# A change to a kernel

A Trainium2 kernel in Tile for eight cores. Each change is traced through the code before it is run; then its result is given, and at the end why.

## The inputs

From the reference program:

~~~python
kernel_name = 'mk_flamingo_gated_d1_seqx_r2_9a1a53'
~~~

The reference program's inputs, by name, type and shape, before any split over the cores:

~~~text
x: bfloat16 [8, 512, 512]
ctx_1024: bfloat16 [8, 512, 512]
g_xattn: bfloat16 [1]
g_ffn: bfloat16 [1]
L0_xattn_w_sim: bfloat16 [1536]
L0_xattn_b_sim: bfloat16 [1]
L0_xattn_W_qv: bfloat16 [2048, 512]
L0_xattn_b_qv: bfloat16 [512]
L0_ffn_Wq: bfloat16 [512, 512]
L0_ffn_Wk: bfloat16 [512, 512]
L0_ffn_Ws: bfloat16 [512, 40]
L0_ffn_Wd: bfloat16 [512, 40]
L0_ffn_Wv: bfloat16 [5, 512, 64]
L0_ffn_Wo: bfloat16 [5, 64, 512]
~~~

## The kernel

This version passes the check below.

~~~python
import concourse.bass as bass
import concourse.tile as tile
from concourse import mybir
from concourse.libnrt import get_dma_mask_from_physical, logical_to_physical_core_id, PhysicalAddress
from concourse.masks import make_identity
BF = mybir.dt.bfloat16
F32 = mybir.dt.float32
ALU = mybir.AluOpType
ACTF = mybir.ActivationFunctionType
AX = mybir.AxisListType
ENG = mybir.EngineType
NT, D, H, E_, DH = 4, 512, 8, 5, 64
SHIFT = 35.0
R_LO, R_HI = 4e-31, 1e26
GROUPS = ((0,), (1,), (2,), (3,))
HALF, DEPTH, PARTS, VPOOL, FNA = (2, 3), (2, 2, 2, 1), (), (0, 1), ()
ORDER = """
J3/a JE3:A J0/t H00/s J1/t JE0:A J2/a H01 H10/t JE1:V H02 JE2:V H11 H12 JM3 X20 JM2 JM0 JM1 LB0
H20/s SQ0 H21 LG0 X21 H22 LB1 XN0 SQ1 X22 LG1 TR0/a XT0 H30/t H31 XV0/s LB2 XN1 TR1/a SQ2 H32 XC0
XT1 LG2 XN2 XV1/s TR2/a XC1 GL0:V X23 GL1:V XT2 K1/s XV2/a @late LB3 SQ3 XC2 LG3 GT0 K0/t Q0/s GL2:A
VG0 XN3 TR3/t KE0:A KE1:A QE0:A XT3 Q1/t S00 GT2 XV3/a S01 QE1:A E00 S10 XC3 VG2 VM0 VF0:G VG1 E01
VM2 GL3:A GT3 VM1 VM3 E10 VF1:V K3/t KE3:A S11 K2/t E11 VG3 S03 VF2:G Q2/t E03 KE2:A QE2:A S13 E13
VF3:V Q3/a S02 S12 E02 E12 QE3:V S211 PV01/a E211 RS01 PV00/a AN01:V S210 MO01:G RS00 S200 PO01
PV10/t PV11/a MO00:V PG01 AN00:A E210 RS10 CR0:G S201 E200 CS0/t PV21/a PO00 AN10:A RS11 PG00 RS21
MO10:G CR1:G E201 AN11:A MO11:G MO21:G PG10 S310 OA0/t CF0 CT0:A PG11 E310 CS1/t PO10 PV20/a CF1
AN21:A RS20 CR2:G OB0/t S311 AN20:A PO11 FN0 S300 GD0 E311 PO21 OA1/t MO20:G CS2/a PV31/a RS31 CF2
CT1:A E300 PO20 OB1/t SD0 PG20 PG21 FN1 S301 MO31:G AN31:A E301 PG31 GD1 OA2/a SD1 CT2:A PV30/a RS30
PO31 AN30:A CR3:G MO30:G W2 PO30 PG30 OB2/a FN2 GD2 OA3/t CS3/a W2 CT3:A OB30/a CF3 FN30 W2 OB31/s
GD3 FN31 SD2 SD3
"""
def input_shard_spec():
    b = ("core_a", "core_b", "hbm")
    return {"x": (b, None, None), "ctx_1024": (b, None, None)}
def kernel(tc, ins, outs):
    nc = tc.nc
    out = outs[0]
    x, ctx = ins["x"], ins["ctx_1024"]
    with (
        tc.sbuf_pool(name="const", bufs=1) as cp,
        tc.sbuf_pool(name="work", bufs=2) as wp,
        tc.sbuf_pool(name="stat", bufs=4) as sp,
        tc.psum_pool(name="pst", bufs=2) as pst,
        tc.psum_pool(name="psa", bufs=2) as psa,
    ):
        early = tc.sbuf_pool(name="early", bufs=1)
        ep = early.__enter__()
        x_sb = ep.tile([128, NT, D], BF, name="x_sb")
        c_sb = ep.tile([128, NT, D], BF, name="c_sb")
        x_v = x[0].rearrange("(p n) d -> p n d", n=NT)
        c_v = ctx[0].rearrange("(p n) d -> p n d", n=NT)
        wrow = ep.tile([12, 128], BF, name="wrow")
        bqb = ep.tile([128, D], BF, name="bqb")
        gg = cp.tile([128, 2], BF, name="gg")
        for t, v in ((x_sb, x_v), (c_sb, c_v)):
            for n in range(0, NT, 2):
                nc.sync.dma_start(t[:, n], v[:, n])
                nc.scalar.dma_start(t[:, n + 1], v[:, n + 1])
        nc.sync.dma_start(wrow[:], ins["L0_xattn_w_sim"].rearrange("(c p) -> c p", p=128))
        nc.sync.dma_start(gg[:, 0:1], ins["g_xattn"].rearrange("(o d) -> o d", o=1).broadcast_to([128, 1]))
        wqv = ep.tile([128, 4, NT, D], BF, name="wqv")
        wqv_src = ins["L0_xattn_W_qv"].rearrange("(a c p) d -> a p c d", a=4, p=128)
        nc.sync.dma_start(wqv[:, 0], wqv_src[0])
        nc.sync.dma_start(bqb[:], ins["L0_xattn_b_qv"].rearrange("(o d) -> o d", o=1).broadcast_to([128, D]))
        nc.sync.dma_start(gg[:, 1:2], ins["g_ffn"].rearrange("(o d) -> o d", o=1).broadcast_to([128, 1]))
        for a in (3, 1, 2):
            nc.sync.dma_start(wqv[:, a], wqv_src[a])
        wv = cp.tile([128, NT, 400], BF, name="wv")
        for c in range(NT):
            nc.sync.dma_start(
                wv[:, c, 0:320].rearrange("p (e k) -> p e k", e=E_),
                ins["L0_ffn_Wv"][:, c * 128 : (c + 1) * 128, :].rearrange("e p k -> p e k"),
            )
        nc.sync.dma_start(wv[:, :, 320:360], ins["L0_ffn_Ws"].rearrange("(c p) g -> p c g", p=128))
        nc.sync.dma_start(wv[:, :, 360:400], ins["L0_ffn_Wd"].rearrange("(c p) g -> p c g", p=128))
        wqk = cp.tile([128, 2, NT, D], BF, name="wqk")
        nc.sync.dma_start(wqk[:, 0], ins["L0_ffn_Wq"].rearrange("(c p) d -> p c d", p=128))
        nc.sync.dma_start(wqk[:, 1], ins["L0_ffn_Wk"].rearrange("(c p) d -> p c d", p=128))
        wo = cp.tile([128, 3, D], BF, name="wo")
        wo_src = ins["L0_ffn_Wo"].rearrange("e k d -> (e k) d")
        nc.sync.dma_start(wo[:, 0:2, :], wo_src[0:256].rearrange("(c p) d -> p c d", p=128))
        nc.sync.dma_start(wo[0:64, 2, :], wo_src[256:320])
        warm = cp.tile([128, D], BF, name="warm")
        idf = cp.tile([128, 128], F32, name="idf")
        ident = cp.tile([128, 128], BF, name="ident")
        ones_r = cp.tile([1, 128], F32, name="ones_r")
        ones_b = cp.tile([128, 128], BF, name="ones_b")
        v_sb = cp.tile([128, NT, H, 65], BF, name="v_sb")
        mhalf = cp.tile([128, 1], F32, name="mhalf")
        nshift = cp.tile([128, 1], F32, name="nshift")
        dummy = cp.tile([128, 1], F32, name="dummy")
        wcol = cp.tile([128, 12], F32, name="wcol")
        w1b = cp.tile([128, 4], BF, name="w1b")
        e_sb = ep.tile([128, NT, D], BF, name="e_sb")
        eT = ep.tile([128, NT, D], BF, name="eT")
        cT = ep.tile([128, NT, D], BF, name="cT")
        epT = ep.tile([128, NT, D], BF, name="epT")
        tg = cp.tile([128, 2], F32, name="tg")
        tbq = ep.tile([128, D], F32, name="tbq")
        w1s = ep.tile([128, NT, D], BF, name="w1s")
        w4s = ep.tile([128, NT, D], BF, name="w4s")
        w14 = w4s
        nm = cp.tile([128, NT], F32, name="nm")
        pT = ep.tile([128, NT, NT, 128], BF, name="pT")
        hqT = cT
        ehT = epT
        x2 = cp.tile([128, NT, D], F32, name="x2")
        xnT = cp.tile([128, NT, 4, 128], BF, name="xnT")
        qk = cp.tile([128, NT, 2, 4, 128], BF, name="qk")
        mask_o = cp.tile([128, NT, H, E_, 2], BF, name="mask_o")
        fin = cp.tile([128, NT, D], BF, name="fin")
        rsall = cp.tile([128, NT, H], F32, name="rsall")
        flag = cp.tile([1, len(GROUPS)], mybir.dt.int32, name="flag")
        pTx = cp.tile([128, NT, NT, H, 128], BF, name="pTx")
        def sl(it):
            return slice(it * 128, (it + 1) * 128)
        with tc.manual_schedule(engines={ENG.PE, ENG.Activation, ENG.DVE, ENG.Pool}):
            nc.vector.memset(warm[:], 0)
            make_identity(nc, idf[:])
            nc.vector.memset(mhalf[:], -0.5)
            nc.vector.memset(nshift[:], -SHIFT)
            nc.scalar.activation(dummy[:], mhalf[:], ACTF.Exp)
            nc.vector.memset(ones_r[:], 1.0)
            nc.vector.memset(ones_b[:], 1.0)
            nc.vector.memset(v_sb[:, :, :, 64:65], 1.0)
            nc.vector.tensor_copy(ident[:], idf[:])
            def warmup(n):
                for _ in range(n):
                    nc.tensor.matmul(wm[:], warm[:, 0:128], warm[:])
            wm = psa.tile([128, D], F32, name="wm", tag="a")
            warmup(9)
            def bn(src):
                st = sp.tile([128, 6], F32, name="st")
                nc.vector.bn_stats(st[:], src)
                return st
            def rstd(mv, n):
                rs = sp.tile([128, n], F32, name="rs")
                nc.gpsimd.tensor_scalar(rs[:], mv[:, :, 1], 1e-5, None, ALU.add)
                nc.gpsimd.tensor_tensor(rs[:], rs[:], mhalf[:, 0:1].to_broadcast([128, n]), ALU.pow)
                return rs
            def aggr(st):
                mv = sp.tile([128, 1, 2], F32, name="mv")
                nc.vector.bn_aggr(mv[:, 0], st[:])
                return mv[:, 0], rstd(mv, 1)
            def apply(it, mv, rs):
                n = it % 2
                nc.vector.tensor_scalar(
                    e_sb[:, it, :], x_sb[:, it, :], mv[:, n, 0:1], rs[:, n : n + 1], ALU.subtract, ALU.mult
                )
            mva = sp.tile([128, 2, 2], F32, name="mva")
            mvb = sp.tile([128, 2, 2], F32, name="mvb")
            b0 = bn(x_sb[:, 0, :])
            b1 = bn(x_sb[:, 1, :])
            nc.vector.bn_aggr(mva[:, 0], b0[:])
            b2 = bn(x_sb[:, 2, :])
            nc.vector.bn_aggr(mva[:, 1], b1[:])
            rsa = rstd(mva, 2)
            b3 = bn(x_sb[:, 3, :])
            nc.vector.bn_aggr(mvb[:, 0], b2[:])
            nc.vector.bn_aggr(mvb[:, 1], b3[:])
            rsb = rstd(mvb, 2)
            apply(0, mva, rsa)
            apply(1, mva, rsa)
            apply(2, mvb, rsb)
            apply(3, mvb, rsb)
            with tc.psum_pool(name="psE", bufs=4) as psE:
                wm = psE.tile([128, D], F32, name="wm2", tag="s")
                for it in range(NT):
                    tag, pool = ("t", pst) if it < 2 else ("a", psa)
                    pt = pool.tile([128, 4, 128], BF, name="ptc", tag=tag)
                    for c in range(4):
                        nc.tensor.transpose(pt[:, c, :], c_sb[:, it, c * 128 : (c + 1) * 128], ident[:])
                    nc.scalar.copy(cT[:, :, sl(it)], pt[:])
                    warmup(1)
                warmup(2)
                wps = psE.tile([128, 12], BF, name="wps", tag="s")
                nc.tensor.transpose(wps[:], wrow[:], ident[0:12, 0:12])
                nc.scalar.copy(wcol[:], wps[:])
                nc.scalar.copy(w1b[:], wps[:, 0:4])
                nc.scalar.activation(tg[:, 0:1], gg[:, 0:1], ACTF.Tanh)
                sims = []
                def sim_tile(it, cs):
                    if cs[0] == 0:
                        st_ = psE.tile([128, D], F32, name="sim", tag="s")
                        sims.append(st_)
                    for c in cs:
                        nc.tensor.matmul(sims[it][:], epT[:, c, sl(it)], cT[:, c, :], start=c == 0, stop=c == NT - 1)
                pts = []
                for c in range(NT):
                    tag, pool = ("t", pst) if c < 2 else ("a", psa)
                    pt = pool.tile([128, NT, 128], BF, name="pte", tag=tag)
                    pts.append(pt)
                    for it in range(NT):
                        nc.tensor.transpose(pt[:, it, :], e_sb[:, it, c * 128 : (c + 1) * 128], ident[:])
                    if c % 2 == 0:
                        nc.vector.tensor_scalar(
                            epT[:, c, :], pt[:], wcol[:, 8 + c : 9 + c], wcol[:, 4 + c : 5 + c], ALU.mult, ALU.add
                        )
                    else:
                        nc.scalar.activation(
                            epT[:, c, :], pt[:], ACTF.Identity, scale=wcol[:, 8 + c : 9 + c], bias=wcol[:, 4 + c : 5 + c]
                        )
                for it in range(NT):
                    sim_tile(it, (0,))
                for it in range(NT):
                    sim_tile(it, (1, 2, 3))
                for c in range(2):
                    nc.vector.tensor_copy(eT[:, c, :], pts[c][:])
                    nc.scalar.copy(eT[:, 2 + c, :], pts[2 + c][:])
                for c in range(NT):
                    nc.gpsimd.tensor_scalar(w1s[:, c, :], wqv[:, 0, c, :], tg[:, 0:1], None, ALU.mult)
                nc.gpsimd.tensor_scalar(tbq[:], bqb[:], tg[:, 0:1], None, ALU.mult)
                for it in (0, 1):
                    nc.gpsimd.tensor_tensor(x2[:, it, :], x_sb[:, it, :], tbq[:], ALU.add)
                e1 = psa.tile([128, NT], F32, name="e1", tag="a")
                for it in range(NT):
                    for c in range(NT):
                        nc.tensor.matmul(
                            e1[:, it : it + 1], eT[:, c, sl(it)], w1b[:, c : c + 1], start=c == 0, stop=c == NT - 1
                        )
                wm = psa.tile([128, D], F32, name="wm", tag="a")
                ps, ss, rcs, dgs = {}, {}, {}, {}
                def mx(it):
                    nc.vector.tensor_reduce(nm[:, it : it + 1], sims[it][:], AX.X, ALU.max, negate=True)
                def ex(it):
                    ps[it] = wp.tile([128, D], BF, name="p", bufs=4)
                    ss[it] = sp.tile([128, 1], F32, name="s")
                    nc.scalar.activation(ps[it][:], sims[it][:], ACTF.Exp, bias=nm[:, it : it + 1], accum_out=ss[it][:])
                def rc(it):
                    rcs[it] = sp.tile([128, 1], F32, name="r")
                    nc.vector.reciprocal(rcs[it][:], ss[it][:])
                def dg(it):
                    dgs[it] = wp.tile([128, 128], BF, name="dg")
                    nc.vector.tensor_scalar(dgs[it][:], ident[:], rcs[it][:], None, ALU.mult)
                def ptr(it):
                    tag, pool = ("t", pst) if it < 2 else ("s", psE)
                    pt = pool.tile([128, 4, 128], F32, name="ptp", tag=tag)
                    for c in range(4):
                        nc.tensor.matmul(pt[:, c, :], ps[it][:, c * 128 : (c + 1) * 128], dgs[it][:])
                    return pt
                for it in range(3):
                    mx(it)
                    ex(it)
                rc(0)
                dg(0)
                mx(3)
                ex(3)
                pt0 = ptr(0)
                warmup(1)
                nc.scalar.copy(pT[:, 0], pt0[:])
                rc(1)
                rc(2)
                dg(1)
                pt1 = ptr(1)
                dg(2)
                pt2 = ptr(2)
                z = cp.tile([128, NT], F32, name="z")
                nc.vector.tensor_tensor(z[:], e1[:], nm[:], ALU.subtract)
                rc(3)
                zm = cp.tile([128, 1], F32, name="zm")
                nc.vector.tensor_reduce(zm[:], z[:], AX.X, ALU.max)
                dg(3)
                zr = psa.tile([1, 128], F32, name="zr", tag="a")
                nc.tensor.matmul(zr[:], zm[:], idf[:])
                nc.vector.tensor_copy(pT[:, 1], pt1[:])
                pt3 = ptr(3)
                nc.scalar.copy(pT[:, 2], pt2[:])
                zx = cp.tile([1, 1], F32, name="zx")
                nc.vector.tensor_reduce(zx[:], zr[:], AX.X, ALU.max, negate=True)
                zb = psa.tile([128, 1], F32, name="zb", tag="a")
                nc.vector.tensor_copy(pT[:, 3], pt3[:])
                def hq_mm(hq, dc, hf):
                    for jt in range(NT):
                        nc.tensor.matmul(
                            hq[:], c_sb[:, jt, dc * 128 : (dc + 1) * 128], pT[:, 2 * hf : 2 * hf + 2, jt, :],
                            start=jt == 0, stop=jt == NT - 1,
                        )
                def hq_out(hq, dc, hf, e):
                    dst, src = hqT[:, dc, hf * 256 : hf * 256 + 256], hq[:].rearrange("p a b -> p (a b)")
                    if e == "A":
                        nc.scalar.activation(dst, src, ACTF.Identity, scale=tg[:, 0:1])
                    else:
                        nc.vector.tensor_scalar(dst, src, tg[:, 0:1], None, ALU.mult)
                def hq_first(dc):
                    hq = psE.tile([128, 2, 128], F32, name="hq", tag="s")
                    hq_mm(hq, dc, 0)
                    hq_out(hq, dc, 0, "A")
                def eh(dc, hf):
                    hs = slice(hf * 256, hf * 256 + 256)
                    nc.vector.tensor_tensor(ehT[:, dc, hs], eT[:, dc, hs], hqT[:, dc, hs], ALU.mult)
                hq_first(0)
                hq_first(1)
                nc.tensor.matmul(zb[:], ones_r[:], zx[:])
                nz = cp.tile([128, 1], F32, name="nz")
                nc.vector.tensor_copy(nz[:], zb[:])
                u = cp.tile([128, NT], BF, name="u")
                nc.scalar.activation(u[:], z[:], ACTF.Exp, bias=nz[:])
                hq_first(2)
                hb = psa.tile([128, 5], F32, name="hb", tag="a")
                for it in range(NT):
                    nc.tensor.matmul(hb[:, 4:5], ones_b[:], u[:, it : it + 1], start=it == 0, stop=it == NT - 1)
                for dc in range(NT):
                    for it in range(NT):
                        nc.tensor.matmul(
                            hb[:, dc : dc + 1], e_sb[:, it, dc * 128 : (dc + 1) * 128], u[:, it : it + 1],
                            start=it == 0, stop=it == NT - 1,
                        )
                rt = cp.tile([128, 1], F32, name="rt")
                nc.vector.reciprocal(rt[:], hb[:, 4:5])
                hcb = cp.tile([128, NT], F32, name="hcb")
                nc.vector.tensor_scalar(hcb[:], hb[:, 0:4], rt[:], tg[:, 0:1], ALU.mult, ALU.mult)
                eh(0, 0)
                eh(1, 0)
                hq_first(3)
                for c in (2, 3, 0, 1):
                    nc.vector.tensor_scalar(w4s[:, c, :], wqv[:, 3, c, :], hcb[:, c : c + 1], None, ALU.mult)
                    if c >= 2:
                        nc.gpsimd.tensor_tensor(w14[:, c, :], w4s[:, c, :], w1s[:, c, :], ALU.add)
                eh(2, 0)
                eh(3, 0)
                for c in (0, 1):
                    nc.vector.tensor_tensor(w14[:, c, :], w4s[:, c, :], w1s[:, c, :], ALU.add)
                for it in (2, 3):
                    nc.gpsimd.tensor_tensor(x2[:, it, :], x_sb[:, it, :], tbq[:], ALU.add)
                nc.scalar.activation(tg[:, 1:2], gg[:, 1:2], ACTF.Tanh)
            with tc.psum_pool(name="pss", bufs=2) as pss:
                hcqs, xns, lns, xvs, gls, wves, prs, pss_, pds = {}, {}, {}, {}, {}, {}, {}, {}, {}
                grp = {0: (0, 0, 2), 1: (0, 1, 2), 2: (2, 0, 1), 3: (3, 0, 1)}
                def copy(e, dst, src):
                    if e == "A":
                        nc.scalar.copy(dst, src)
                    else:
                        nc.vector.tensor_copy(dst, src)
                def psum(tag, shape, dt, name):
                    pool, tg_ = {"t": (pst, "t"), "a": (psa, "a"), "s": (pss, "sc")}[tag]
                    return pool.tile(shape, dt, name=name, tag=tg_)
                def vg(e):
                    return nc.vector if e == "V" else nc.gpsimd
                def u_W(n, _, e):
                    wm = psum("s", [128, D], F32, "wm")
                    for _ in range(n):
                        nc.tensor.matmul(wm[:], warm[:, 0:128], warm[:])
                def u_J(dc, _, e, t):
                    pss_["j", dc] = hq = psum(t, [128, 2, 128], F32, "hq")
                    hq_mm(hq, dc, 1)
                def u_JE(dc, _, e):
                    hq_out(pss_["j", dc], dc, 1, e)
                def u_JM(dc, _, e):
                    eh(dc, 1)
                def u_H(it, gi, e, t=None):
                    src, w = ((hqT, wqv[:, 1]), (ehT, wqv[:, 2]), (eT, w14))[gi]
                    if gi == 0:
                        hcqs[it] = psum(t, [128, D], F32, "hcq")
                    for c in range(NT):
                        nc.tensor.matmul(
                            hcqs[it][:], src[:, c, sl(it)], w[:, c, :], start=gi == 0 and c == 0, stop=gi == 2 and c == NT - 1
                        )
                def u_X2(it, _, e):
                    sm = sp.tile([128, 1], F32, name="sm")
                    nc.vector.scalar_tensor_tensor(
                        x2[:, it, :], hcqs[it][:], 0.0, x2[:, it, :], ALU.add, ALU.add, accum_out=sm[:]
                    )
                    lns[it] = sm
                def u_LB(it, _, e):
                    ng = sp.tile([128, 1], F32, name="ng")
                    nc.gpsimd.tensor_scalar(ng[:], lns[it][:], -1.0 / D, None, ALU.mult)
                    lns[it] = ng
                def u_SQ(it, _, e):
                    xns[it] = wp.tile([128, D], BF, name="xn", bufs=4)
                    ss = sp.tile([128, 1], F32, name="ssq")
                    nc.scalar.activation(xns[it][:], x2[:, it, :], ACTF.Square, bias=lns[it][:], accum_out=ss[:])
                    lns[it] = lns[it], ss
                def u_LG(it, _, e):
                    ng, ss = lns[it]
                    rs = sp.tile([128, 1], F32, name="rs2")
                    nc.gpsimd.tensor_scalar(rs[:], ss[:], 1.0 / D, 1e-5, ALU.mult, ALU.add)
                    nc.gpsimd.tensor_tensor(rs[:], rs[:], mhalf[:], ALU.pow)
                    nc.gpsimd.tensor_tensor(ng[:], ng[:], rs[:], ALU.mult)
                    lns[it] = ng, rs
                def u_XN(it, _, e):
                    nb, rs = lns[it]
                    nc.scalar.activation(xns[it][:], x2[:, it, :], ACTF.Identity, bias=nb[:], scale=rs[:])
                xhl = {}
                def u_XH(it, _, e):
                    xhl[it] = cp.tile([128, 2, D], BF, name=f"xhl{it}")
                    if e == "A":
                        nc.scalar.copy(xhl[it][:, 0], x2[:, it, :])
                    else:
                        nc.gpsimd.tensor_copy(xhl[it][:, 0], x2[:, it, :])
                def u_XL(it, _, e):
                    nc.gpsimd.tensor_tensor(xhl[it][:, 1], x2[:, it, :], xhl[it][:, 0], ALU.subtract)
                def u_TR(it, _, e, t):
                    pss_["tr", it] = pt = psum(t, [128, 4, 128], BF, "ptx")
                    for c in range(4):
                        nc.tensor.transpose(pt[:, c, :], xns[it][:, c * 128 : (c + 1) * 128], ident[:])
                def u_XT(it, _, e):
                    nc.scalar.copy(xnT[:, it], pss_["tr", it][:])
                def u_XV(it, _, e, t):
                    pss_["xv", it] = pv = psum(t, [128, 400], F32, "pv")
                    for c in range(NT):
                        nc.tensor.matmul(pv[:], xnT[:, it, c, :], wv[:, c, :], start=c == 0, stop=c == NT - 1)
                def gl_of(it):
                    g, n, ng = grp[it]
                    if g not in gls:
                        gls[g] = (
                            wp.tile([128, ng, 16, E_], F32, name="gl", tag=f"gl{ng}"),
                            wp.tile([128, ng, 8, E_], F32, name="th", tag=f"th{ng}"),
                        )
                    return gls[g][0][:, n], gls[g][1][:, n]
                def u_XC(it, _, e):
                    pv = pss_["xv", it]
                    gl, th = gl_of(it)
                    xvs[it] = wp.tile([128, 320], BF, name="xv", bufs=4)
                    nc.scalar.activation(xvs[it][:], pv[:, 0:320], ACTF.Copy, scale=0.5)
                    nc.scalar.activation(th, pv[:, 320:360].rearrange("p (g e) -> p g e", e=E_), ACTF.Tanh, scale=0.5)
                def u_GL(it, _, e):
                    gl, th = gl_of(it)
                    copy(e or "V", gl, pss_["xv", it][:, 320:400].rearrange("p (g e) -> p g e", e=E_))
                def u_GT(g, _, e):
                    gl, th = gls[g]
                    ng = grp[g][2]
                    m1 = wp.tile([128, ng, 16], F32, name="m1", tag=f"m1{ng}")
                    nc.vector.tensor_reduce(m1[:], gl[:], AX.X, ALU.max)
                    eq = wp.tile([128, ng, 16, E_], F32, name="eq", tag=f"eq{ng}")
                    nc.vector.tensor_tensor(
                        eq[:], gl[:], m1[:].unsqueeze(3).to_broadcast([128, ng, 16, E_]), ALU.is_ge
                    )
                    nc.vector.scalar_tensor_tensor(eq[:], eq[:], -1e30, gl[:], ALU.mult, ALU.add)
                    m2 = wp.tile([128, ng, 16], F32, name="m2", tag=f"m2{ng}")
                    nc.vector.tensor_reduce(m2[:], eq[:], AX.X, ALU.max)
                    mk = wp.tile([128, ng, 8, E_], F32, name="mk", tag=f"mk{ng}")
                    nc.vector.tensor_tensor(
                        mk[:], gl[:, :, 0:8, :], m2[:, :, 0:8].unsqueeze(3).to_broadcast([128, ng, 8, E_]), ALU.is_ge
                    )
                    wves[g] = wve = wp.tile([128, 8 * ng, E_, 2], BF, name="wve", tag=f"wve{ng}")
                    nc.vector.scalar_tensor_tensor(
                        wve[:],
                        th[:].rearrange("p t h e -> p (t h) e").unsqueeze(3).to_broadcast([128, 8 * ng, E_, 2]),
                        1.0,
                        mk[:].rearrange("p t h e -> p (t h) e").unsqueeze(3).to_broadcast([128, 8 * ng, E_, 2]),
                        ALU.add, ALU.mult,
                    )
                    for n in range(ng):
                        nc.vector.tensor_tensor(
                            mask_o[:, g + n],
                            gl[:, n, 8:16, :].unsqueeze(3).to_broadcast([128, 8, E_, 2]),
                            m2[:, n, 8:16].unsqueeze(2).unsqueeze(3).to_broadcast([128, 8, E_, 2]),
                            ALU.is_ge,
                        )
                def vprod(eng, it, lo, hi):
                    if it not in prs:
                        prs[it] = wp.tile([128, E_, 8, DH], BF, name="pr", bufs=4)
                    ne = hi - lo
                    wve, h0 = wves[grp[it][0]], grp[it][1] * 8
                    eng.tensor_tensor(
                        prs[it][:, lo:hi].rearrange("p e h (a b) -> p e h a b", b=2),
                        xvs[it][:, lo * 64 : hi * 64].rearrange("p (e a b) -> p e a b", e=ne, b=2).unsqueeze(2).to_broadcast([128, ne, 8, 32, 2]),
                        wve[:, h0 : h0 + 8, lo:hi, :].rearrange("p h e b -> p e h b").unsqueeze(3).to_broadcast([128, ne, 8, 32, 2]),
                        ALU.mult,
                    )
                def u_VG(it, _, e):
                    if it in VPOOL:
                        vprod(nc.gpsimd, it, 3, 5)
                        nc.gpsimd.tensor_tensor(prs[it][:, 4], prs[it][:, 3], prs[it][:, 4], ALU.add)
                    else:
                        vprod(nc.gpsimd, it, 4, 5)
                def u_VM(it, _, e):
                    vprod(nc.vector, it, 0, 3 if it in VPOOL else 4)
                    pr = prs[it]
                    if it in VPOOL:
                        nc.vector.tensor_tensor(pr[:, 1], pr[:, 1], pr[:, 2], ALU.add)
                    else:
                        nc.vector.tensor_tensor(pr[:, 0:2], pr[:, 0:2], pr[:, 2:4], ALU.add)
                    nc.vector.tensor_tensor(pr[:, 0], pr[:, 0], pr[:, 1], ALU.add)
                def u_VF(it, _, e):
                    vg(e).tensor_tensor(v_sb[:, it, :, 0:64], prs[it][:, 0], prs[it][:, 4], ALU.add)
                def qk_mm(it, a, t):
                    pss_["qk"[a], it] = pq = psum(t, [128, 4, 128], F32, "pq")
                    for hp in range(4):
                        for c in range(NT):
                            nc.tensor.matmul(
                                pq[:, hp, :], wqk[:, a, c, hp * 128 : (hp + 1) * 128], xnT[:, it, c, :],
                                start=c == 0, stop=c == NT - 1,
                            )
                def u_Q(it, _, e, t):
                    qk_mm(it, 0, t)
                def u_K(it, _, e, t):
                    qk_mm(it, 1, t)
                def u_QE(it, _, e):
                    copy(e, qk[:, it, 0], pss_["q", it][:])
                def u_KE(it, _, e):
                    copy(e, qk[:, it, 1], pss_["k", it][:])
                pTv = pTx[:].rearrange("p i j (hp par) n -> p i j par hp n", par=2)
                pTh = pTx[:].rearrange("p i j h n -> p i (j h n)").rearrange("p i (a j h n) -> p i a j h n", a=2, j=NT, h=4)
                def prob(it, jt, h):
                    return pTh[:, it, h // 4, jt, h % 4, :] if it in HALF else pTx[:, it, jt, h, :]
                def u_S(it, j, e, jp=None):
                    pss_["s", it, j, jp] = sc = pss.tile([128, 2, 4, 128], F32, name="sc", tag="sc")
                    if jp is None:
                        todo = [(sc[:, par, hp, :], j, hp, par) for hp in range(4) for par in range(2)]
                    else:
                        todo = [
                            (sc[:, par, 2 * q + n, :], 2 * jp + q, 2 * j + n, par)
                            for q in range(2) for n in range(2) for par in range(2)
                        ]
                    for o, jt, hp, par in todo:
                        ps_ = slice(par * 64, par * 64 + 64)
                        nc.tensor.matmul(o, qk[ps_, jt, 1, hp, :], qk[ps_, it, 0, hp, :])
                def u_E(it, j, e, jp=None):
                    if jp is None:
                        dst = pTv[:, it, j]
                    else:
                        dst = pTh[:, it, j, 2 * jp : 2 * jp + 2].rearrange("p j (hp par) n -> p par (j hp) n", par=2)
                    nc.scalar.activation(dst, pss_["s", it, j, jp][:], ACTF.Exp, bias=nshift[:], scale=0.125)
                ats, cts = {}, {}
                def u_PV(it, a, e, t):
                    if it not in ats:
                        ats[it] = (
                            lp.tile([128, H, DH], BF, name=f"an{it}"),
                            lp.tile([128, H, E_, 2], BF, name=f"mo{it}"),
                            lp.tile([128, H, E_, DH], BF, name=f"po{it}"),
                        )
                    h0 = 4 * a
                    pss_["av", it, a] = av = psum(t, [128, 4, 65], F32, "av")
                    for h in range(4):
                        for jt in range(NT):
                            nc.tensor.matmul(
                                av[:, h, :], prob(it, jt, h0 + h), v_sb[:, jt, h0 + h, :],
                                start=jt == 0, stop=jt == NT - 1,
                            )
                def rs_of(it, a):
                    return rsall[:, it, 4 * a : 4 * a + 4].unsqueeze(2)
                def u_RS(it, a, e):
                    nc.vector.reciprocal(rs_of(it, a), pss_["av", it, a][:, :, 64:65])
                def u_AN(it, a, e):
                    copy(e, ats[it][0][:, 4 * a : 4 * a + 4, :], pss_["av", it, a][:, :, 0:64])
                def u_MO(it, a, e):
                    h0 = 4 * a
                    vg(e).tensor_tensor(
                        ats[it][1][:, h0 : h0 + 4], mask_o[:, it, h0 : h0 + 4],
                        rs_of(it, a).unsqueeze(2).to_broadcast([128, 4, E_, 2]), ALU.mult,
                    )
                def omul(eng, it, a, lo, hi):
                    an, mo, po = ats[it]
                    h0, ne = 4 * a, hi - lo
                    eng.tensor_tensor(
                        po[:, h0 : h0 + 4, lo:hi, :].rearrange("p h e (a b) -> p h e a b", b=2),
                        an[:, h0 : h0 + 4, :].rearrange("p h (a b) -> p h a b", b=2).unsqueeze(2).to_broadcast([128, 4, ne, 32, 2]),
                        mo[:, h0 : h0 + 4, lo:hi, :].unsqueeze(3).to_broadcast([128, 4, ne, 32, 2]),
                        ALU.mult,
                    )
                    if DEPTH[it]:
                        for n in (2, 1)[: DEPTH[it]]:
                            eng.tensor_tensor(
                                po[:, h0 : h0 + n, lo:hi], po[:, h0 : h0 + n, lo:hi], po[:, h0 + n : h0 + 2 * n, lo:hi],
                                ALU.add,
                            )
                def u_PG(it, a, e):
                    omul(vg(e), it, a, 4, 5)
                def u_PO(it, a, e):
                    omul(nc.vector, it, a, 0, 4)
                def u_OA(it, part, e, t=None):
                    pf = ats[it][2][:].rearrange("p h e k -> p h (e k)")
                    half = list(range(4 >> DEPTH[it]))
                    hl = half + [h + 4 for h in half]
                    if it in PARTS:
                        todo = hl[: len(half)] if part == 0 else hl[len(half) :]
                    else:
                        todo = hl
                    if part == 0 and t != "=":
                        pss_["oa", it] = psum(t, [128, 3, 128], F32, "pct")
                    pt = pss_["oa", it]
                    if it in PARTS and part == 0:
                        nc.tensor.matmul(pt[:].rearrange("p a b -> p (a b)"), warm[:, 0:128], warm[:, 0:384], start=True, stop=False)
                    for ch in (2, 0, 1):
                        w = 64 if ch == 2 else 128
                        for h in todo:
                            nc.tensor.matmul(
                                pt[0:w, ch, :], pf[:, h, ch * 128 : ch * 128 + w], ident[:],
                                start=h == hl[0] and it not in PARTS, stop=h == hl[-1] and (ch == 1 or it not in PARTS),
                            )
                def u_CT(it, _, e):
                    pt = pss_["oa", it]
                    if it not in cts:
                        cts[it] = lp.tile([128, 3, 128], BF, name=f"ct{it}")
                    for dst, src in ((cts[it][:, 0:2, :], pt[:, 0:2, :]), (cts[it][0:64, 2, :], pt[0:64, 2, :])):
                        g_ = tg[0 : dst.shape[0], 1:2]
                        if it not in FNA:
                            copy(e, dst, src)
                        elif e == "A":
                            nc.scalar.activation(dst, src, ACTF.Identity, scale=g_)
                        else:
                            nc.vector.tensor_scalar(dst, src, g_, None, ALU.mult)
                def cols(it, n):
                    return slice(n * 256, n * 256 + 256) if it == 3 else slice(0, D)
                def u_OB(it, n, e, t):
                    ct, cs = cts[it], cols(it, n)
                    if t != "=":
                        pss_["ob", it, n] = psum(t, [128, cs.stop - cs.start], F32, "fo")
                    fo = pss_["ob", it, n]
                    if it in FNA:
                        for k in range(2):
                            nc.tensor.matmul(fo[:], ident[:], xhl[it][:, k, cs], start=k == 0, stop=False)
                    nc.tensor.matmul(fo[:], ct[:, 0, :], wo[:, 0, cs], start=it not in FNA, stop=False)
                    nc.tensor.matmul(fo[:], ct[:, 1, :], wo[:, 1, cs], start=False, stop=False)
                    nc.tensor.matmul(fo[:], ct[0:64, 2, :], wo[0:64, 2, cs], start=False, stop=True)
                def u_FN(it, n, e):
                    cs = cols(it, n)
                    if it in FNA:
                        copy(e, fin[:, it, cs], pss_["ob", it, n][:])
                        return
                    nc.vector.scalar_tensor_tensor(
                        fin[:, it, cs], pss_["ob", it, n][:], tg[:, 1:2], x2[:, it, cs], ALU.mult, ALU.add
                    )
                oks = {}
                def u_CR(g, _, e):
                    ts = GROUPS[g]
                    oks[g] = okt = sp.tile([128, 2, len(ts) * H], BF, name="okt", tag=f"okt{g}", bufs=1)
                    rv = rsall[:, ts[0] : ts[-1] + 1, :].rearrange("p t h -> p (t h)")
                    vg(e).tensor_scalar(okt[:, 0], rv, R_LO, None, ALU.is_gt)
                    vg(e).tensor_scalar(okt[:, 1], rv, R_HI, None, ALU.is_lt)
                def u_CS(g, _, e, t):
                    okt = oks[g]
                    pss_["cs", g] = cnt = psum(t, [1, 2 * len(GROUPS[g]) * H], F32, "cnt")
                    nc.tensor.matmul(cnt[:], ones_b[:, 0:1], okt[:].rearrange("p a b -> p (a b)"))
                def u_CF(g, _, e):
                    with nc.allow_low_precision("exact small integer count"):
                        nc.vector.tensor_reduce(flag[:, g : g + 1], pss_["cs", g][:], AX.X, ALU.add)
                def exact(it):
                    for h in range(H):
                        hp, ps_ = h // 2, slice((h % 2) * 64, (h % 2) * 64 + 64)
                        sn = pst.tile([128, NT, 128], F32, name="sn", tag="t")
                        nc.tensor.matmul(sn[:], qk[ps_, it, 0, hp, :], qk[ps_, :, 1, hp, :])
                        snv = sn[:].rearrange("p a b -> p (a b)")
                        nmx = lp.tile([128, 1], F32, name="nmx")
                        nc.vector.tensor_reduce(nmx[:], snv, AX.X, ALU.max, negate=True)
                        nc.vector.tensor_scalar(nmx[:], nmx[:], 0.125, None, ALU.mult)
                        p = lp.tile([128, D], BF, name="pf")
                        nc.scalar.activation(p[:], snv, ACTF.Exp, bias=nmx[:], scale=0.125)
                        pt = pst.tile([128, 4, 128], BF, name="ptf", tag="t")
                        for c in range(4):
                            nc.tensor.transpose(pt[:, c, :], p[:, c * 128 : (c + 1) * 128], ident[:])
                        nc.scalar.copy(prob(it, slice(0, NT), h), pt[:])
                issued = []
                def u_GD(g, _, e):
                    n_all = 2 * H * 128 * len(GROUPS[g])
                    n_ok = nc.values_load(
                        flag[0:1, g : g + 1], engines=[ENG.PE, ENG.Activation, ENG.DVE], min_val=0, max_val=n_all
                    )
                    again = [t for t in issued if t[0] in REDO and t[1] in GROUPS[g]]
                    with tc.If(n_ok < n_all, preferred_fallthrough_block=False):
                        for it in GROUPS[g]:
                            exact(it)
                        for n, it, j, e in again:
                            reader = {"OA": ("CT", it, 0), "OB": ("FN", it, j)}.get(n)
                            held = reader and reader not in [t[:3] for t in again]
                            units[n](it, j, "A" if e == "A" else "V", *("=" if held else REDO[n]))
                pieces = [(0, 0, D), (1, 0, D), (2, 0, 256), (2, 256, D), (3, 0, 256), (3, 256, D)]
                o_v = out.rearrange("r (p n) d -> p r n d", n=NT)
                def send(its):
                    for arm in tc.SwitchCoreId([ENG.Pool, ENG.SP], n=256):
                        r = arm.logical % 8
                        base = arm.logical - r
                        dst = PhysicalAddress.from_phys(
                            logical_to_physical_core_id(base, arm.node_id_4), node_id=arm.node_id_4
                        )
                        if r == 0 and 0 in its:
                            cc.wait_entry_barrier(synchronizes=[stage[:]])
                        for n, (it, c0, c1) in enumerate(pieces):
                            if it not in its:
                                continue
                            if r:
                                local = cc.sems[len(pieces)]
                                mask = get_dma_mask_from_physical(arm.pa.phys, dst.phys)
                                cc.remote_dma(
                                    stage[:, r - 1, it, c0:c1], fin[:, it, c0:c1], remote_sem=cc.sems[n], pid=dst.pnc,
                                    routing_id=dst.rid, dma_engine_mask=mask, local_sem=local,
                                )
                            else:
                                tot = 0
                                for k in range(1, 8):
                                    ph = logical_to_physical_core_id(base + k, arm.node_id_4)
                                    tot += bin(get_dma_mask_from_physical(ph, dst.phys)).count("1")
                                cc.wait_inc(cc.sems[n], tot, acquire=[stage[:, :, it, c0:c1]])
                                nc.sync.dma_start(o_v[:, 0, it, c0:c1], fin[:, it, c0:c1])
                                nc.sync.dma_start(o_v[:, 1:8, it, c0:c1], stage[:, :, it, c0:c1])
                        if r and 3 in its:
                            cc.wait_inc(local, bin(mask).count("1") * len(pieces), acquire_for_writing=[fin[:]], block_collective=True)
                REDO = {n: () for n in ("RS", "AN", "MO", "PG", "PO", "CT", "FN")} | {"PV": "a", "OA": "t", "OB": "t"}
                units = {
                    n: f for n, f in (
                        ("W", u_W), ("J", u_J), ("JE", u_JE), ("JM", u_JM), ("H", u_H), ("X2", u_X2), ("LB", u_LB), ("SQ", u_SQ), ("LG", u_LG), ("XN", u_XN), ("XH", u_XH), ("XL", u_XL), ("TR", u_TR), ("XT", u_XT),
                        ("XV", u_XV), ("XC", u_XC), ("GL", u_GL), ("GT", u_GT), ("VG", u_VG), ("VM", u_VM), ("VF", u_VF),
                        ("Q", u_Q), ("K", u_K), ("QE", u_QE), ("KE", u_KE), ("S", u_S), ("E", u_E), ("PV", u_PV),
                        ("RS", u_RS), ("AN", u_AN), ("MO", u_MO), ("PG", u_PG), ("PO", u_PO), ("OA", u_OA), ("CT", u_CT),
                        ("OB", u_OB), ("FN", u_FN), ("CR", u_CR), ("CS", u_CS), ("CF", u_CF), ("GD", u_GD),
                    )
                }
                late, to_send = None, []
                toks = ORDER.split()
                for k, tok in enumerate(toks):
                    if tok == "@late":
                        early.__exit__(None, None, None)
                        late = tc.sbuf_pool(name="late", bufs=1)
                        lp = late.__enter__()
                        stage = lp.tile([128, 7, NT, D], BF, name="stage")
                        cch = tc.collective(replica_groups=[list(range(8))], shared_outs=[stage[:]], sems=len(pieces) + 1)
                        cc = cch.__enter__()
                        continue
                    tok, _, tag = tok.partition("/")
                    name, _, e = tok.partition(":")
                    n = "X2" if name[:2] == "X2" else name.rstrip("0123456789")
                    ix = [int(c) for c in name[len(n) :]] + [0]
                    if n == "SD":
                        to_send.append(ix[0])
                        if not (k + 1 < len(toks) and toks[k + 1].startswith("SD")):
                            send(to_send)
                            to_send = []
                        continue
                    more = (tag,) if tag else (ix[2],) if n in ("S", "E") and len(ix) == 4 else ()
                    units[n](ix[0], ix[1], e, *more)
                    issued.append((n, ix[0], ix[1], e))
                cch.__exit__(None, None, None)
                late.__exit__(None, None, None)
~~~

## The check

Each version is built for the chip and then run in the instruction-level simulator with its race detector on. The run must end, and the outputs must be finite and agree with the reference within bounds. A version can fail by a data race, a semaphore race, a deadlock, NaN or inf, wrong values, a read of memory that it has not written, or a refusal by the build. The simulator fills memory that was never written with NaN and refuses most reads of bytes that still belong to an earlier tile. Tile gives a tile its slot at its first write; tiles of one tag take their slots in the order in which the code first writes them, while other ready work may be reordered; a deadlock over slots is found when the kernel is built.

## Change 1, to the kernel above

~~~diff
--- before.py
+++ after.py
@@ -23,10 +23,10 @@
 VF3:V Q3/a S02 S12 E02 E12 QE3:V S211 PV01/a E211 RS01 PV00/a AN01:V S210 MO01:G RS00 S200 PO01
 PV10/t PV11/a MO00:V PG01 AN00:A E210 RS10 CR0:G S201 E200 CS0/t PV21/a PO00 AN10:A RS11 PG00 RS21
 MO10:G CR1:G E201 AN11:A MO11:G MO21:G PG10 S310 OA0/t CF0 CT0:A PG11 E310 CS1/t PO10 PV20/a CF1
-AN21:A RS20 CR2:G OB0/t S311 AN20:A PO11 FN0 S300 GD0 E311 PO21 OA1/t MO20:G CS2/a PV31/a RS31 CF2
-CT1:A E300 PO20 OB1/t SD0 PG20 PG21 FN1 S301 MO31:G AN31:A E301 PG31 GD1 OA2/a SD1 CT2:A PV30/a RS30
-PO31 AN30:A CR3:G MO30:G W2 PO30 PG30 OB2/a FN2 GD2 OA3/t CS3/a W2 CT3:A OB30/a CF3 FN30 W2 OB31/s
-GD3 FN31 SD2 SD3
+AN21:A RS20 CR2:G OB0/t S311 AN20:A PO11 FN0 S300 W3 GD0 E311 PO21 OA1/t MO20:G CS2/a PV31/a RS31
+CF2 CT1:A E300 PO20 OB1/t SD0 PG20 PG21 FN1 S301 MO31:G AN31:A E301 PG31 W3 GD1 OA2/a SD1 CT2:A
+PV30/a RS30 PO31 AN30:A CR3:G MO30:G W2 PO30 PG30 OB2/a FN2 W3 GD2 OA3/t CS3/a W2 CT3:A OB30/a CF3
+FN30 W2 OB31/s W1 GD3 FN31 SD2 SD3
 """
 def input_shard_spec():
     b = ("core_a", "core_b", "hbm")
~~~

### Trace

1. The diff only edits `ORDER`.
   - Hunk line 1: `W3` goes between `S300` and `GD0`; `CF2` wraps to the next line.
   - Line 2: `W3` goes between `PG31` and `GD1`.
   - Line 3: `W3` goes between `FN2` and `GD2`.
   - Line 4: `W1` goes between `OB31/s` and `GD3`.

   Each new token runs `u_W`: one tile of tag "sc" in pool `pss`, plus 3 or 1 matmuls from `warm`. All other tokens keep their order.

2. Parsing. `W3` gives `name.rstrip(digits)` = "W" and `ix` = [3, 0]; `tag` is empty, so the call is `u_W(3, 0, "")`. The name W exists in `units`. W is not in `REDO`, so the filter that builds `again` skips the new entries in `issued`. This part closes.

3. Operands. `nc.tensor.matmul(wm[:], warm[:, 0:128], warm[:])` reads bf16 SBUF that `nc.vector.memset(warm[:], 0)` wrote, and writes 512 fp32 columns. The Trainium skill's PSUM page sets one bank, 2 KiB, as the limit of one matmul; 512 × 4 = 2048 bytes fits. Nothing reads `wm`, so no value changes.

4. Slots. `psum("s", ...)` maps to `(pss, "sc")`, and `pss` has `bufs=2`. The tag's largest tile is `sc`, `[128, 2, 4, 128]` fp32 = 4096 bytes, two banks; two slots take four banks. `pst` and `psa` take two banks each, so all 8 are used and no third "sc" slot exists. Each new `wm` must take a slot that has been released.

5. Who holds the slots at the first `W3`? The users of "sc" before it run: `S201 E200 ... E201 ... S310 ... E310 ... S311 ... S300 W3`. `S201` is released by its reader `E201`, which stands before `S310`. `S310` is released by `E310`, which stands before `S311`. `S311` has `ix` [3, 1, 1, 0], so its key is ("s", 3, 1, 1); its reader `E311` stands after `GD0`. `S300` has its reader `E300` later still. At the first `W3`, therefore, both slots hold live score tiles, one awaiting `E311` and one awaiting `E300`.

6. Can the new `wm` wait for `E311`? Its first write is the first of the three PE matmuls, which needs the slot released by the activation in `u_E(3, 1, ..., 1)`. In the text the sequence is: PE `S311`, PE `S300`, PE `W3`, then `GD0`, then Activation `E311`. `manual_schedule` names PE, Activation, DVE and Pool, so their streams follow the written order.

7. Does `GD0` really stand between them? `u_GD` calls `nc.values_load(... engines=[ENG.PE, ENG.Activation, ENG.DVE])` and opens `tc.If(n_ok < n_all, ...)`. The If is scheduled as one discrete unit, and its body issues PE and Activation work (`exact`, then the redo units). PE reaches it only after `W3`. `E311` lies beyond it and cannot move in front. So `W3` needs the release from `E311`, `E311` needs `GD0` placed, and `GD0` needs `W3` placed: a closed cycle.

8. Could the old order have shown the same shortage? There the next "sc" tile after `S300` was `S301`, first written after `E311` and `E300`; nothing asked for a third slot while `GD0` stood in between. The earlier `W2` tokens come after `E301`, with no live score tile. The cycle is specific to the first new token.

9. Second `W3`, before `GD1`: `E311`, `E300` and `E301` have all been issued, so both slots are free. It closes.

10. Third `W3`, before `GD2`: only earlier `wm` tiles have used "sc" since, and none has a reader. It closes.

11. `W1` before `GD3`: `OB31/s` holds one slot until `FN31`; `wm` takes the other, last used by the preceding `W2`. In the redo, `OB31` is reissued with "=" because `FN31` has not been issued, so it needs no new "sc" slot; `exact` uses tag "t". It closes.

12. Weighing: three insertions find a free slot. The first asks for a third "sc" tile while two are live, and the release it needs lies past an If that PE must reach after it. Nothing depends on data or timing. The forecast is a deadlock over slots, found when the kernel is built.

Verdict before the run: it deadlocks (chance of passing: 3 in 100).

### Result

The version deadlocked.

~~~text
concourse.bass_interp.DeadlockException: Deadlock detected!
Tile wm_1214 (needed by I-1215, InstMatmult from kernel.py::341) is waiting for a slot of tag 'sc' of pool 'pss' (bufs=2); all of that tag's slots are held by sc_1191, sc_1205.
If the tiles on a line above must be live at the same time, raise bufs= for their tag or give some of them another tag.
Core 0, ins I-1216, InstMatmult from kernel.py::341 deadlocked waiting for instruction I-1215, InstMatmult from kernel.py::341 to start in instruction I-1216
Core 0, ins I-1217, InstMatmult from kernel.py::341 deadlocked waiting for instruction I-1216, InstMatmult from kernel.py::341 to start in instruction I-1217
Core 0, ins I-1220, InstTensorLoad from kernel.py::646 deadlocked waiting for instruction I-1217, InstMatmult from kernel.py::341 to start in instruction I-1220
Core 0, ins I-1224, InstRegisterAlu from kernel.py::646 deadlocked waiting for instruction I-1220, InstTensorLoad from kernel.py::646 to start in instruction I-1224
Core 0, ins I-1226, InstRegisterAlu from kernel.py::646 deadlocked waiting for instruction I-1224, InstRegisterAlu from kernel.py::646 to start in instruction I-1226
Core 0, ins I-1229, InstSeqAssert from kernel.py::646 deadlocked waiting for inst
~~~

## Why change 1 failed

Another version passed the same check. Against the failing version:

~~~diff
--- before.py
+++ after.py
@@ -23,10 +23,10 @@
 VF3:V Q3/a S02 S12 E02 E12 QE3:V S211 PV01/a E211 RS01 PV00/a AN01:V S210 MO01:G RS00 S200 PO01
 PV10/t PV11/a MO00:V PG01 AN00:A E210 RS10 CR0:G S201 E200 CS0/t PV21/a PO00 AN10:A RS11 PG00 RS21
 MO10:G CR1:G E201 AN11:A MO11:G MO21:G PG10 S310 OA0/t CF0 CT0:A PG11 E310 CS1/t PO10 PV20/a CF1
-AN21:A RS20 CR2:G OB0/t S311 AN20:A PO11 FN0 S300 W3 GD0 E311 PO21 OA1/t MO20:G CS2/a PV31/a RS31
-CF2 CT1:A E300 PO20 OB1/t SD0 PG20 PG21 FN1 S301 MO31:G AN31:A E301 PG31 W3 GD1 OA2/a SD1 CT2:A
-PV30/a RS30 PO31 AN30:A CR3:G MO30:G W2 PO30 PG30 OB2/a FN2 W3 GD2 OA3/t CS3/a W2 CT3:A OB30/a CF3
-FN30 W2 OB31/s W1 GD3 FN31 SD2 SD3
+AN21:A RS20 CR2:G OB0/t S311 AN20:A PO11 FN0 S300 W3/t GD0 E311 PO21 OA1/t MO20:G CS2/a PV31/a RS31
+CF2 CT1:A E300 PO20 OB1/t SD0 PG20 PG21 FN1 S301 MO31:G AN31:A E301 PG31 W3/t GD1 OA2/a SD1 CT2:A
+PV30/a RS30 PO31 AN30:A CR3:G MO30:G W2 PO30 PG30 OB2/a FN2 W3/t GD2 OA3/t CS3/a W2 CT3:A OB30/a CF3
+FN30 W2 OB31/s W1/t GD3 FN31 SD2 SD3
 """
 def input_shard_spec():
     b = ("core_a", "core_b", "hbm")
@@ -335,8 +335,8 @@
                     return pool.tile(shape, dt, name=name, tag=tg_)
                 def vg(e):
                     return nc.vector if e == "V" else nc.gpsimd
-                def u_W(n, _, e):
-                    wm = psum("s", [128, D], F32, "wm")
+                def u_W(n, _, e, t="s"):
+                    wm = psum(t, [128, D], F32, "wm")
                     for _ in range(n):
                         nc.tensor.matmul(wm[:], warm[:, 0:128], warm[:])
                 def u_J(dc, _, e, t):
~~~

The first inserted `W3` asks for a third "sc" tile while both slots are live. `psum("s", ...)` maps to `(pss, "sc")`, opened with `bufs=2`.

The ids fit the order. `sc_1191` is `S311`: its eight matmuls are 1192 to 1199, `AN20` takes 1200, `PO11` 1201 to 1203 and `FN0` 1204. `sc_1205` is `S300`, with matmuls 1206 to 1213. `wm_1214` follows, with I-1215 to I-1217 as its three matmuls.

The only readers of those score tiles, `E311` and `E300`, stand after `GD0`. `u_GD` calls `nc.values_load` for PE, Activation and DVE and opens `tc.If`, whose block is scheduled as one unit that instructions outside it cannot be interleaved with. The order is fixed for those engines under `manual_schedule`, and the message shows the load I-1220 waiting for I-1217. So the matmul needs a slot that only code after `GD0` releases, and `GD0` waits for the matmul. The deciding rule, from the message and code, is that a tile needs a free slot of its tag at its first write.

The repair's `t="s"` parameter and the first `W3/t` move that tile to `pst`, where `CT0`, `CF1` and `FN0` have already read the recent "t" tiles. This cures the cycle. The remaining `W2` tokens still use "sc"; they follow `E301`, so no score tile is live there.

On a chip. The build stops while the instructions are being ordered, so no program exists and nothing reaches a chip.

The trace in hindsight. Step 5 decided it: two slots, with `S311` and `S300` both unread at the first `W3`; step 7 closed the cycle through `GD0`. The message names exactly two holders, `sc_1191` and `sc_1205`, and shows I-1220 waiting behind I-1217, which bears out step 7's claim that PE reaches the load only after `W3`. The deadlock itself answers step 6's question, though the printed lines stop before they name `E311`.

Steps 9 to 11 found free "sc" slots at the three later insertions. That is not run: the build stopped at the first, and the passing version moves all four to "t". No step rested on lines left out.

To carry over. When filler matmuls that allocate a PSUM tile are inserted into a hand-ordered schedule, count the live tiles of that tag at the insertion point, and check whether their readers come only after a runtime branch that the same engine must reach after the filler.
